# A change to a kernel

A Trainium2 kernel in raw Bass for eight cores. Each change is traced through the code before it is run; then its result is given, and at the end why.

## The inputs

From the reference program:

~~~python
kernel_name = 'mk_recurrent_d1_jaxref_1024_e88181'
def setup_inputs(seed: int = 0):
    np.random.seed(seed)
    _w = jnp.asarray
    def _L0_attn_setup():
        import jax, jax.numpy as jnp
        import numpy as np
        HEADS = 8
        KS = 4
        ST = 2
        key = jax.random.key(seed)
        k1, k2, k3, k4 = jax.random.split(key, 4)
        B, L, C = (8, 2048, 1024)
        s = C ** (-0.5)
        x = jax.random.normal(k1, (B, L, C), dtype=jnp.float32)
        w_qkv = jax.random.normal(k2, (C, 3 * C), dtype=jnp.float32) * s
        w_out = jax.random.normal(k3, (C, C), dtype=jnp.float32) * s
        b_out = jax.random.normal(k4, (C,), dtype=jnp.float32)
        return {'x': x, 'w_qkv': w_qkv, 'w_out': w_out, 'b_out': b_out}
    _L0_attn_in = _L0_attn_setup()
    def _L0_ffn_setup():
        import jax, jax.numpy as jnp
        import numpy as np
        import math
        BETA = 0.9
        THRESHOLD = 1.0
        NUM_STEPS = 5
        ALPHA = 2.0
        @jax.custom_vjp
        def spike_fn(u):
            return (u > 0).astype(u.dtype)
        def _spike_fwd(u):
            return (spike_fn(u), u)
        def _spike_bwd(u, g):
            s = jnp.pi / 2.0 * ALPHA * u
            return (g * (ALPHA / 2.0) / (1.0 + s * s),)
        spike_fn.defvjp(_spike_fwd, _spike_bwd)
        key = jax.random.key(seed)
        k1, k2, k3 = jax.random.split(key, 3)
        n_embd = 1024
        x = jax.random.normal(k1, (4, 2048, n_embd), dtype=jnp.float32)
        W_fc = jax.random.normal(k2, (4 * n_embd, n_embd), dtype=jnp.float32) / math.sqrt(n_embd)
        W_proj = jax.random.normal(k3, (n_embd, 4 * n_embd), dtype=jnp.float32) / math.sqrt(4 * n_embd)
        return {'x': x, 'W_fc': W_fc, 'W_proj': W_proj}
    _L0_ffn_in = _L0_ffn_setup()
    _d = {
        "L0_attn_x": _L0_attn_in["x"],
        "L0_attn_w_qkv": _L0_attn_in["w_qkv"],
        "L0_attn_w_out": _L0_attn_in["w_out"],
        "L0_attn_b_out": _L0_attn_in["b_out"],
        "L0_ffn_W_fc": _L0_ffn_in["W_fc"],
        "L0_ffn_W_proj": _L0_ffn_in["W_proj"],
    }
    _x0 = _d["L0_attn_x"]
    _d["L0_attn_x"] = jax.random.normal(jax.random.fold_in(jax.random.key(seed), 1), (8, 4096, 1024), dtype=_x0.dtype)
    del _x0
    return _d
~~~

## The kernel

This version passes the check below.

~~~python
import contextlib
import numpy as np
import ml_dtypes
import concourse.bass as bass
import concourse.mybir as mybir
from concourse.bass_utils import run_bass_kernel_spmd
F32 = mybir.dt.float32
BF16 = mybir.dt.bfloat16
AF = mybir.ActivationFunctionType
ALU = mybir.AluOpType
AX = mybir.AxisListType
BF = ml_dtypes.bfloat16
L = 4096
C = 1024
NH = 8
FF = 4096
NS = 8
NT = 32
NA = 33
RING = 1024 + 128
SCALE = 1.0 / 32.0
EPS = 1e-5
NEG = -1.0e30
THS = (0.24419428096993973, 0.4639691338428854, 0.6861859295255306,
       0.9059607823984763, 1.0839784132255623)
def build_consts():
    band = np.zeros((128, 128), np.float32)
    away = np.full((128, 128), NEG, np.float32)
    wneg = np.full((128, 2, 8), NEG, np.float32)
    for p in range(128):
        m = p // 2
        for w in range(2):
            for key in range(2 * m - 2 + 2 * w, 2 * m + 2 + 2 * w):
                wneg[p, w, key % 8] = 0.0
                if 0 <= key < 128:
                    band[p, key] = 1.0
                    away[p, key] = 0.0
    cb = np.concatenate([np.eye(128, dtype=np.float32), band, away], axis=1).astype(BF)
    cf = np.zeros((128, 32), np.float32)
    cf[:, 0:16] = wneg.reshape(128, 16)
    cf[:, 16] = EPS
    cf[:, 18] = 1.0
    cf[0:2, 18] = 0.0
    cf[:, 19] = 1.0
    cf[126:128, 19] = 0.0
    cf[:, 20] = 2.0
    cf[0:2, 20] = 1.0
    cf[:, 21] = 2.0
    cf[126:128, 21] = 1.0
    return cb, cf
def super_of(i):
    return min(i // 4, NS - 1)
def ring_col(i):
    s = super_of(i)
    if 124 * i >= 512 * s:
        return 512 * (s % 2) + 124 * i - 512 * s
    return 512 * ((s - 1) % 2) + 124 * i - 512 * (s - 1)
def dup_width(s):
    return 128 - 16 * s
FILL = {28: 2, 29: 4, 30: 3, 31: 3, 32: 3}
EARLY = range(29, NA)
def dense_order():
    first = [("qk", 0, h) for h in range(16)] + [("v", i, nh) for i in range(4) for nh in range(2)]
    before, after, fc = [], [], 0
    for i in range(NA):
        s, j = i // 4, i % 4
        now = [("v", i + 4, nh) for nh in range(2)] if i + 4 < NA else []
        if s + 1 < NS:
            now += [("qk", s + 1, 4 * j + h) for h in range(4)]
        now += [("fc", 0, fc + k) for k in range(FILL.get(i, 0))]
        fc += FILL.get(i, 0)
        before.append(now)
        after.append([("o", i - 2, nh) for nh in range(2)] if i >= 2 else [])
    last = [("fc", 0, fc)] + [("o", NT - 1, nh) for nh in range(2)]
    rest = [("fc", 0, n) for n in range(fc + 1, 32)] + [("fc", s, n) for s in range(1, NS) for n in range(32)]
    return first, before, after, last, rest
FIRST, BEFORE, AFTER, LAST, REST = dense_order()
DENSE = FIRST + [g for i in range(NA) for g in BEFORE[i] + AFTER[i]] + LAST + REST
DENSE_AT = {g: n for n, g in enumerate(DENSE)}
COUNT, _done = [], {"act": 0, "dve": 0}
for _kind, _w, _p in DENSE:
    _e = "dve" if _kind == "o" else "act"
    _done[_e] += 1
    COUNT.append((_e, _done[_e]))
def done_with(g):
    return DENSE_AT[g] + 1
def evacuated(g):
    return COUNT[DENSE_AT[g]][1]
def turn_xn(t):
    return t + 1 if t < 8 else 2 * (t - 8) + 10
def turn_p(i):
    return 2 * i + 9 if i < 24 else 57 + (i - 24)
def build_program():
    nc = bass.Bass("TRN2", target_bir_lowering=False)
    x_d = nc.dram_tensor("x", [L, C], F32, kind="ExternalInput").ap()
    wqkv_d = nc.dram_tensor("w_qkv", [C, 3 * C], F32, kind="ExternalInput").ap()
    wout_d = nc.dram_tensor("w_out", [C, C], F32, kind="ExternalInput").ap()
    bout_d = nc.dram_tensor("b_out", [128, C], F32, kind="ExternalInput").ap()
    wfcT_d = nc.dram_tensor("w_fcT", [C, FF], F32, kind="ExternalInput").ap()
    wprojT_d = nc.dram_tensor("w_projT", [FF, C], F32, kind="ExternalInput").ap()
    out_d = nc.dram_tensor("out", [L, C], F32, kind="ExternalOutput").ap()
    xn_sc = nc.dram_tensor("xn_sc", [NS, 128, 8 * 512], BF16, kind="Internal").ap()
    st_sc = nc.dram_tensor("st_sc", [L, C], BF16, kind="Internal").ap()
    wfc_sc = nc.dram_tensor("wfc_sc", [C, FF // 2], BF16, kind="Internal").ap()
    wpr_sc = nc.dram_tensor("wpr_sc", [FF, C], BF16, kind="Internal").ap()
    cb_np, cf_np = build_consts()
    cb_h = nc.inline_tensor(cb_np, "c_bf")
    cf_h = nc.inline_tensor(cf_np, "c_f32")
    SB_BASE = 16448
    A = {}
    def sb(name, shape, dtype, off):
        A[name] = nc.alloc_sbuf_tensor_at(name, shape, dtype, offset=SB_BASE + off)
    sb("cb", [128, 384], BF16, 211072)
    sb("cf", [128, 32], F32, 512)
    sb("zero", [128, 1], F32, 512 + 4 * 24)
    nc.const_aps.register(F32, 0.0, A["zero"].ap())
    sb("wq", [128, 8 * 3 * C], BF16, 1024)
    sb("wo", [128, 8 * C], BF16, 50176)
    sb("fcA", [128, 4 * FF], BF16, 66560)
    sb("xs", [128, 8 * C], F32, 66560)
    sb("xt", [128, 3 * C], F32, 99328)
    sb("xnb", [128, 2 * C], BF16, 111616)
    sb("qr", [128, NH * RING], BF16, 115712)
    sb("kr", [128, NH * RING], BF16, 134144)
    sb("xnT", [128, 8 * RING], BF16, 152576)
    sb("vr", [128, 5 * C], BF16, 171008)
    sb("pw", [128, 1024], BF16, 185344)
    sb("pwT", [128, 2 * 1024], BF16, 187392)
    sb("oT", [128, NH * 512], BF16, 191488)
    sb("stt", [128, 2 * C], BF16, 199680)
    sb("bo", [128, C], F32, 203776)
    sb("cc", [128, 64], F32, 207872)
    sb("cw", [128, 128], F32, 208128)
    sb("ce", [128, 128], F32, 208640)
    sb("cg", [128, 128], F32, 209152)
    sb("cm", [128, 16], F32, 209664)
    sb("cz", [128, 16], F32, 209728)
    sb("cr", [128, 16], F32, 209792)
    sb("cp", [128, 64], BF16, 209856)
    sb("bn", [128, 2 * 12], F32, 209984)
    sb("mv", [128, 2 * 4], F32, 210080)
    sb("fcB", [128, 4 * FF], BF16, 1024)
    sb("hsb", [128, 32 * 512], BF16, 33792)
    sb("xnc", [128, 2 * 4096], BF16, 99328)
    sb("prA", [128, 16 * C], BF16, 115712)
    sb("prB", [128, 16 * C], BF16, 148480)
    sb("hrl", [128, 4 * 512], BF16, 181248)
    sb("xi", [128, 3 * C], F32, 185344)
    sb("sti", [128, 2 * C], BF16, 197632)
    sb("acc", [128, 2 * C], BF16, 201728)
    sb("gsb", [128, 2 * C], BF16, 205824)
    pD = [nc.alloc_psum_tensor("pD%d" % b, [128, 512], F32) for b in range(3)]
    pS = nc.alloc_psum_tensor("pS", [128, 1024], F32)
    pT = nc.alloc_psum_tensor("pT", [128, 1024], BF16)
    pO = nc.alloc_psum_tensor("pO", [128, 1024], F32)
    pY = (pS[:, 0:512], pS[:, 512:1024], pO[:, 0:512], pO[:, 512:1024])
    eye, band, away = A["cb"][:, 0:128], A["cb"][:, 128:256], A["cb"][:, 256:384]
    qr = A["qr"][:].rearrange("p (h c) -> p h c", h=NH)
    kr = A["kr"][:].rearrange("p (h c) -> p h c", h=NH)
    xnT = A["xnT"][:].rearrange("p (k c) -> p k c", k=8)
    oT = A["oT"][:].rearrange("p (h c) -> p h c", h=NH)
    stack = contextlib.ExitStack()
    def sem(name):
        return stack.enter_context(nc.semaphore("s_" + name))
    d_c, d_bo, d_wo, d_fa, d_fb, d_cf, d_cp = (
        sem("d_" + n) for n in ("c", "bo", "wo", "fa", "fb", "cf", "cp"))
    d_x0 = [sem("d_x0%d" % n) for n in range(8)]
    d_w = [sem("d_w%d" % n) for n in range(6)]
    d_x = [sem("d_x%d" % n) for n in range(3)]
    d_xs = [sem("d_xs%d" % n) for n in range(2)]
    d_st = [sem("d_st%d" % n) for n in range(2)]
    d_p = [sem("d_p%d" % n) for n in range(4)]
    d_xn = [sem("d_xn%d" % n) for n in range(2)]
    d_i = [sem("d_i%d" % n) for n in range(3)]
    d_s = [sem("d_s%d" % n) for n in range(2)]
    d_o = [sem("d_o%d" % n) for n in range(3)]
    p_d, p_s, p_t, p_o, p_y = (sem("p_" + n) for n in ("d", "s", "t", "o", "y"))
    a_w, a_d, a_e, a_ln, a_rs, a_pt, a_ot, a_g = (
        sem("a_" + n) for n in ("w", "d", "e", "ln", "rs", "pt", "ot", "g"))
    v_me, v_d, v_va, v_xn, v_xt, v_sm, v_cd, v_pw, v_dup, v_h, v_ac, v_ot = (
        sem("v_" + n) for n in ("me", "d", "va", "xn", "xt", "sm", "cd", "pw", "dup", "h", "ac", "ot"))
    PIECES = (range(18, 27), range(16, 18), range(0, 16), range(27, 32))
    FC_FIRST = [fc for piece in PIECES for fc in piece]
    def fc_order(s):
        return FC_FIRST if s == 0 else list(range(32))
    def x_tile(t):
        return A["xs"][:, C * t: C * t + C] if t < 8 else A["xt"][:, C * ((t - 8) % 3): C * ((t - 8) % 3) + C]
    def x_landed(t):
        return (d_x0[t], 16) if t < 8 else (d_x[(t - 8) % 3], 16 * ((t - 8) // 3 + 1))
    def tensor_engine(E):
        def dense(g):
            n = DENSE_AT[g]
            kind, w, part = g
            bank = pD[n % 3]
            if n >= 3:
                who, cnt = COUNT[n - 3]
                E.wait_ge(a_d if who == "act" else v_d, cnt)
            for kc in range(8):
                if kind == "qk":
                    if kc == 0 and w == 0 and part % 4 == 0:
                        E.wait_ge(d_w[part // 4], 16)
                    if kc == 0 and part == 0:
                        E.wait_ge(v_xt, 4 * w + 4)
                    base = 3 * C * kc + 128 * part
                    c0 = 512 * (w % 2)
                    mm = E.matmul(bank[:], A["wq"][:, base: base + 128], xnT[:, kc, c0: c0 + 512],
                                  start=(kc == 0), stop=(kc == 7))
                elif kind == "v":
                    if kc == 0 and w == 0:
                        E.wait_ge(d_w[4 + part], 16)
                    if kc == 0 and part == 0:
                        E.wait_ge(v_xt, 4 * super_of(w) + 4)
                    base = 3 * C * kc + 2 * C + 512 * part
                    c0 = ring_col(w)
                    mm = E.matmul(bank[:], xnT[:, kc, c0: c0 + 128], A["wq"][:, base: base + 512],
                                  start=(kc == 0), stop=(kc == 7))
                elif kind == "fc":
                    if kc == 0 and part == 0:
                        E.wait_ge(d_xn[w % 2], 16 * (w // 2 + 1))
                    if kc == 0 and w == 0 and part in (0, 16):
                        E.wait_ge(d_fa if part == 0 else d_fb, 64)
                    w0 = 2048 * kc + 128 * (part % 16)
                    x0 = 4096 * (w % 2) + 512 * kc
                    mm = E.matmul(bank[:], A["fcA" if part < 16 else "fcB"][:, w0: w0 + 128],
                                  A["xnc"][:, x0: x0 + 512], start=(kc == 0), stop=(kc == 7))
                else:
                    if kc == 0 and w == 0 and part == 0:
                        E.wait_ge(d_wo, 16)
                    if kc == 0 and part == 0:
                        E.wait_ge(a_ot, w + 2)
                    base = C * kc + 512 * part
                    c0 = 128 * w % 512
                    mm = E.matmul(bank[:], oT[:, kc, c0: c0 + 128], A["wo"][:, base: base + 512],
                                  start=(kc == 0), stop=(kc == 7))
            mm.then_inc(p_d, 1)
        def turn_xn_tile(t):
            E.wait_ge(v_xn, t + 1)
            if 1 <= t < 8:
                E.wait_ge(v_xt, t)
            elif t >= 8:
                E.wait_ge(a_pt, t - 8 + 1)
            for c in range(8):
                c0 = C * (t % 2) + 128 * c
                mm = E.transpose(pT[:, 128 * c: 128 * (c + 1)], A["xnb"][:, c0: c0 + 128], eye)
            mm.then_inc(p_t, 1)
        def scores(i):
            s, c0 = super_of(i), ring_col(i)
            E.wait_ge(a_d, evacuated(("qk", s, 15)))
            if i % 8 == 0 and 8 <= i < 32:
                E.wait_ge(v_dup, i // 8)
            if i > 0:
                E.wait_ge(v_sm, i)
            for h in range(NH):
                mm = E.matmul(pS[:, 128 * h: 128 * (h + 1)], qr[:, h, c0: c0 + 128], kr[:, h, c0: c0 + 128],
                              start=True, stop=True)
            mm.then_inc(p_s, 1)
        def turn_weights(i):
            E.wait_ge(v_pw, i + 1)
            if i + 7 < NT:
                E.wait_ge(v_xt, i + 8)
            else:
                E.wait_ge(a_pt, i)
            for h in range(NH):
                mm = E.transpose(pT[:, 128 * h: 128 * (h + 1)], A["pw"][:, 128 * h: 128 * (h + 1)], eye)
            mm.then_inc(p_t, 1)
        def attend(i):
            E.wait_ge(a_pt, i + 1)
            E.wait_ge(a_d, evacuated(("v", i, 1)))
            if i > 0:
                E.wait_ge(a_ot, i)
            for h in range(NH):
                v0 = C * (i % 5) + 128 * h
                w0 = 1024 * (i % 2) + 128 * h
                mm = E.matmul(pO[:, 128 * h: 128 * (h + 1)], A["vr"][:, v0: v0 + 128],
                              A["pwT"][:, w0: w0 + 128], start=True, stop=True)
            mm.then_inc(p_o, 1)
        E.wait_ge(d_c, 32)
        for t in range(4):
            turn_xn_tile(t)
        for n, g in enumerate(FIRST):
            dense(g)
            if n in (17, 19, 21, 23):
                turn_xn_tile(4 + (n - 17) // 2)
        scores(0)
        for i in range(NA):
            for g in BEFORE[i]:
                dense(g)
            turn_weights(i)
            if i + 1 in EARLY:
                scores(i + 1)
            for g in AFTER[i]:
                dense(g)
            if i + 8 < NT:
                turn_xn_tile(i + 8)
            attend(i)
            if i + 1 < NA and i + 1 not in EARLY:
                scores(i + 1)
        for g in LAST:
            dense(g)
        for s in range(NS):
            for g in REST:
                if g[1] == s:
                    dense(g)
            for tt in range(4):
                for nh in range(2):
                    m = 8 * s + 2 * tt + nh
                    if m >= 4:
                        E.wait_ge(v_ac, m - 3)
                    for k, fc in enumerate(fc_order(s)):
                        if m % 8 == 0:
                            E.wait_ge(v_h, 32 * s + (fc + 1 if s > 0 else max(fc_order(0)[:k + 1]) + 1))
                        if m == 0:
                            for n, piece in enumerate(PIECES):
                                if fc == piece[0]:
                                    E.wait_ge(d_p[n], 16)
                        h0 = 512 * fc + 128 * tt
                        w0 = C * (fc % 16) + 512 * nh
                        mm = E.matmul(pY[m % 4], A["hsb"][:, h0: h0 + 128],
                                      A["prA" if fc < 16 else "prB"][:, w0: w0 + 512],
                                      start=(k == 0), stop=(k == 31))
                    mm.then_inc(p_y, 1)
    def scalar_engine(E):
        def evacuate(g):
            n = DENSE_AT[g]
            kind, w, part = g
            E.wait_ge(p_d, n + 1)
            if kind == "qk":
                if part == 0 and w >= 2:
                    E.wait_ge(p_s, 4 * (w - 1) + 1)
                dst = (qr if part < 8 else kr)[:, part % 8, 512 * (w % 2): 512 * (w % 2) + 512]
            elif kind == "fc":
                if 32 * w + part >= 4:
                    E.wait_ge(v_h, 32 * w + part - 3)
                dst = A["hrl"][:, 512 * (part % 4): 512 * (part % 4) + 512]
            else:
                if part == 0 and w >= 5:
                    E.wait_ge(p_o, w - 4)
                c0 = C * (w % 5) + 512 * part
                dst = A["vr"][:, c0: c0 + 512]
            E.activation(dst, pD[n % 3][:], AF.Relu if kind == "fc" else AF.Copy).then_inc(a_d, 1)
        def rstd(t):
            mv = A["mv"][:, 4 * (t % 2): 4 * (t % 2) + 4]
            E.wait_ge(v_va, t + 1)
            E.activation(mv[:, 2:3], mv[:, 1:2], AF.Ln, bias=A["cf"][:, 16:17]).then_inc(a_ln, 1)
            E.wait_ge(a_ln, t + 1)
            E.activation(mv[:, 3:4], mv[:, 2:3], AF.Exp, scale=-0.5).then_inc(a_rs, 1)
        def take_xn(t):
            E.wait_ge(p_t, turn_xn(t))
            E.activation(xnT[:, :, 128 * t: 128 * t + 128], pT[:].rearrange("p (k c) -> p k c", k=8),
                         AF.Copy).then_inc(v_xt, 1)
        def exps(i):
            E.wait_ge(v_cd, i + 1)
            E.activation(A["ce"][:], A["cw"][:], AF.Exp, scale=SCALE).then_inc(a_e, 1)
        def take_weights(i):
            E.wait_ge(p_t, turn_p(i))
            if i >= 2:
                E.wait_ge(p_o, i - 1)
            w0 = 1024 * (i % 2)
            E.activation(A["pwT"][:, w0: w0 + 1024], pT[:], AF.Copy).then_inc(a_pt, 1)
        def take_output(i):
            lo = 0 if i == 0 else 2
            hi = 128 if i == NA - 1 else 126
            t0, t1 = 124 * i + lo, 124 * i + hi
            E.wait_ge(p_o, i + 1)
            old = (t1 - 1 - 512) // 128
            if old >= 0:
                E.wait_ge(p_d, done_with(("o", old, 1)))
            src = pO[:].rearrange("p (h c) -> p h c", h=NH)
            cut = min(t1, 512 * (t0 // 512 + 1))
            take = E.activation(oT[:, :, t0 % 512: t0 % 512 + cut - t0], src[:, :, lo: lo + cut - t0], AF.Copy)
            if cut < t1:
                take = E.activation(oT[:, :, 0: t1 - cut], src[:, :, lo + cut - t0: hi], AF.Copy)
            take.then_inc(a_ot, 1)
        E.wait_ge(d_c, 32)
        E.activation(A["mv"][:, 7:8], A["cf"][:, 18:19], AF.Ln, bias=A["cf"][:, 16:17]).then_inc(a_w, 1)
        rstd(0)
        E.wait_ge(a_w, 1)
        rstd(1)
        for t in range(4):
            take_xn(t)
            if t < 2:
                rstd(t + 2)
        for n, g in enumerate(FIRST):
            evacuate(g)
            if n in (15, 17, 19, 21):
                rstd(4 + (n - 15) // 2)
        for i in range(NA):
            if i in EARLY:
                exps(i)
            if i > 0:
                take_output(i - 1)
            if i not in EARLY:
                evacuate(BEFORE[i][0])
                exps(i)
            for n, g in enumerate(BEFORE[i][0 if i in EARLY else 1:]):
                if n == 4 and 0 < i and i + 10 < NT:
                    rstd(i + 10)
                evacuate(g)
            if i == 0:
                rstd(8)
            take_weights(i)
            if i == 0:
                rstd(9)
                rstd(10)
        take_output(NA - 1)
        for g in LAST:
            if g[0] == "fc":
                evacuate(g)
        def gate(tt):
            E.wait_ge(v_ac, 2 * tt + 2)
            if tt >= 2:
                E.wait_ge(v_ot, tt - 1)
            g0 = C * (tt % 2)
            E.activation(A["gsb"][:, g0: g0 + C], A["acc"][:, g0: g0 + C], AF.Silu, scale=0.2).then_inc(a_g, 1)
        for s in range(NS):
            for g in REST:
                if g[1] != s:
                    continue
                evacuate(g)
                if g[2] == 3 and s > 0:
                    gate(4 * s - 1)
            for tt in range(3):
                gate(4 * s + tt)
        gate(4 * NS - 1)
    def vector_engine(E):
        me = [0]
        def own(instr):
            me[0] += 1
            return instr.then_inc(v_me, 1)
        def statistics(t):
            b = A["bn"][:, 12 * (t % 2): 12 * (t % 2) + 12]
            mv = A["mv"][:, 4 * (t % 2): 4 * (t % 2) + 4]
            E.wait_ge(*x_landed(t))
            E.bn_stats(b[:, 0:6], x_tile(t)[:, 0:512])
            own(E.bn_stats(b[:, 6:12], x_tile(t)[:, 512:1024]))
            E.wait_ge(v_me, me[0])
            E.bn_aggr(mv[:, 0:2], b).then_inc(v_va, 1)
        def normalise(t):
            mv = A["mv"][:, 4 * (t % 2): 4 * (t % 2) + 4]
            E.wait_ge(a_rs, t + 1)
            if t >= 2:
                E.wait_ge(p_t, turn_xn(t - 2))
            E.tensor_scalar(A["xnb"][:, C * (t % 2): C * (t % 2) + C], x_tile(t),
                            mv[:, 0:1], mv[:, 3:4], ALU.subtract, ALU.mult).then_inc(v_xn, 1)
        def take_xn(t):
            s, j = t // 4, t % 4
            E.wait_ge(p_t, turn_xn(t))
            if s >= 2 and j == 0:
                E.wait_ge(p_d, done_with(("v", 4 * (s - 1), 1)))
                E.wait_ge(d_xs[s % 2], 16 * (s // 2))
            src = pT[:].rearrange("p (k c) -> p k c", k=8)
            if s >= 2 and s % 2 == 0 and j == 0:
                E.tensor_copy(xnT[:, :, 1024: 1024 + dup_width(s)], src[:, :, 0: dup_width(s)])
            c0 = 512 * (s % 2) + 128 * j
            E.tensor_copy(xnT[:, :, c0: c0 + 128], src).then_inc(v_xt, 1)
        def ring_heads(s):
            n = dup_width(s)
            E.wait_ge(a_d, evacuated(("qk", s, 15)))
            E.tensor_copy(qr[:, :, 1024: 1024 + n], qr[:, :, 0:n])
            E.tensor_copy(kr[:, :, 1024: 1024 + n], kr[:, :, 0:n]).then_inc(v_dup, 1)
        def compact(i):
            E.wait_ge(p_s, i + 1)
            scored = pS[:].rearrange("p (h j) -> p h j", h=NH)
            own(E.tensor_tensor(scored, scored, away.unsqueeze(1).broadcast_to([128, NH, 128]), ALU.add))
            E.wait_ge(v_me, me[0])
            E.tensor_reduce(A["cc"][:].rearrange("p (h b) -> p h b", h=NH),
                            pS[:].rearrange("p (h a b) -> p h b a", h=NH, b=8),
                            AX.X, ALU.max).then_inc(v_sm, 1)
            E.wait_ge(v_sm, i + 1)
            cw = A["cw"][:].rearrange("p (w h b) -> p w h b", w=2, h=NH)
            own(E.tensor_tensor(
                cw, A["cc"][:].rearrange("p (h b) -> p h b", h=NH).unsqueeze(1).broadcast_to([128, 2, NH, 8]),
                A["cf"][:, 0:16].rearrange("p (w b) -> p w b", w=2).unsqueeze(2).broadcast_to([128, 2, NH, 8]),
                ALU.add))
            E.wait_ge(v_me, me[0])
            flat = A["cw"][:].rearrange("p (g b) -> p g b", b=8)
            own(E.tensor_reduce(A["cm"][:], flat, AX.X, ALU.max))
            E.wait_ge(v_me, me[0])
            E.tensor_tensor(flat, flat, A["cm"][:].unsqueeze(2).broadcast_to([128, 16, 8]),
                            ALU.subtract).then_inc(v_cd, 1)
        def spread(i):
            ce = A["ce"][:].rearrange("p (g b) -> p g b", b=8)
            E.wait_ge(a_e, i + 1)
            own(E.tensor_reduce(A["cz"][:], ce, AX.X, ALU.add))
            E.wait_ge(v_me, me[0])
            own(E.reciprocal(A["cr"][:], A["cz"][:]))
            E.wait_ge(v_me, me[0])
            if i == 0 or i == NA - 1:
                r0, f = (0, 18) if i == 0 else (8, 19)
                own(E.tensor_scalar(A["cr"][:, r0: r0 + 8], A["cr"][:, r0: r0 + 8], A["cf"][:, f: f + 1],
                                    None, ALU.mult))
                E.wait_ge(v_me, me[0])
            own(E.tensor_tensor(A["cg"][:].rearrange("p (g b) -> p g b", b=8), ce,
                                A["cr"][:].unsqueeze(2).broadcast_to([128, 16, 8]), ALU.mult))
            E.wait_ge(v_me, me[0])
            own(E.tensor_tensor(A["cp"][:], A["cg"][:, 0:64], A["cg"][:, 64:128], ALU.add))
            E.wait_ge(v_me, me[0])
            if i > 0:
                E.wait_ge(p_t, turn_p(i - 1))
            E.tensor_tensor(
                A["pw"][:].rearrange("p (h a b) -> p h a b", h=NH, b=8),
                A["cp"][:].rearrange("p (h b) -> p h b", h=NH).unsqueeze(2).broadcast_to([128, NH, 16, 8]),
                band.rearrange("p (a b) -> p a b", b=8).unsqueeze(1).broadcast_to([128, NH, 16, 8]),
                ALU.mult).then_inc(v_pw, 1)
        def add_bias(t, nh):
            n = DENSE_AT[("o", t, nh)]
            E.wait_ge(p_d, n + 1)
            if nh == 0 and t >= 2:
                E.wait_ge(d_st[t % 2], 16 * (t // 2))
            times = A["cf"][:, 20:21] if t == 0 else A["cf"][:, 21:22] if t == NT - 1 else 2.0
            c0 = C * (t % 2) + 512 * nh
            E.scalar_tensor_tensor(A["stt"][:, c0: c0 + 512], A["bo"][:, 512 * nh: 512 * nh + 512], times,
                                   pD[n % 3][:], ALU.mult, ALU.add).then_inc(v_d, 1)
        def square(n):
            E.wait_ge(a_d, evacuated(("fc", n // 32, n % 32)))
            h0, c0 = 512 * (n % 4), 512 * (n % 32)
            hr = A["hrl"][:, h0: h0 + 512]
            E.tensor_tensor(A["hsb"][:, c0: c0 + 512], hr, hr, ALU.mult).then_inc(v_h, 1)
        statistics(0)
        statistics(1)
        for t in range(2):
            normalise(t)
            statistics(t + 2)
        normalise(2)
        normalise(3)
        for t in range(4, 8):
            statistics(t)
            normalise(t)
            if t > 4:
                take_xn(t - 1)
        take_xn(7)
        E.wait_ge(d_c, 32)
        for i in range(NA):
            compact(i)
            if i in EARLY:
                for _k, t, nh in AFTER[i - 1]:
                    add_bias(t, nh)
            spread(i)
            if i == 0:
                statistics(8)
                normalise(8)
                statistics(9)
                normalise(9)
                statistics(10)
            for kind, _s, fc in BEFORE[i]:
                if kind == "fc":
                    square(fc)
            if 1 <= i and i + 10 < NT:
                statistics(i + 10)
            if 1 <= i and i + 9 < NT:
                normalise(i + 9)
            if i == 2:
                E.wait_ge(d_bo, 16)
            if i + 1 not in EARLY:
                for _k, t, nh in AFTER[i]:
                    add_bias(t, nh)
            if i + 8 < NT:
                take_xn(i + 8)
            if i % 8 == 7 and i < 24:
                ring_heads(i // 4 + 1)
        for kind, t, part in LAST:
            if kind == "fc":
                square(part)
            else:
                add_bias(t, part)
        def spikes(m):
            tt, nh = m // 2, m % 2
            ah = A["acc"][:, C * (tt % 2) + 512 * nh: C * (tt % 2) + 512 * nh + 512]
            E.wait_ge(p_y, m + 1)
            if tt >= 2:
                E.wait_ge(a_g, tt - 1)
            own(E.tensor_single_scalar(ah, pY[m % 4], THS[0], ALU.is_gt))
            for k in range(1, 5):
                E.wait_ge(v_me, me[0])
                step = E.scalar_tensor_tensor(ah, pY[m % 4], THS[k], ah, ALU.is_gt, ALU.add)
                if k < 4:
                    own(step)
            step.then_inc(v_ac, 1)
        def finish(tt):
            g = A["gsb"][:, C * (tt % 2): C * (tt % 2) + C]
            xi = A["xi"][:, C * (tt % 3): C * (tt % 3) + C]
            E.wait_ge(a_g, tt + 1)
            E.wait_ge(d_s[tt % 2], 16 * (tt // 2 + 1))
            own(E.tensor_tensor(g, A["sti"][:, C * (tt % 2): C * (tt % 2) + C], g, ALU.mult))
            E.wait_ge(v_me, me[0])
            E.wait_ge(d_i[tt % 3], 16 * (tt // 3 + 1))
            E.tensor_tensor(xi, xi, g, ALU.add).then_inc(v_ot, 1)
        for s in range(NS):
            for kind, _s, fc in REST:
                if _s == s:
                    square(32 * s + fc)
                    if fc == 5 and s > 0:
                        finish(4 * s - 1)
            if s == 0:
                E.wait_ge(d_st[0], 16 * (NT // 2))
                E.wait_ge(d_st[1], 16 * (NT // 2))
            for tt in range(4):
                spikes(8 * s + 2 * tt)
                if tt > 0:
                    finish(4 * s + tt - 1)
                spikes(8 * s + 2 * tt + 1)
        finish(4 * NS - 1)
    def sync_engine(E):
        E.dma_start(A["cb"][:], cb_h.ap()).then_inc(d_c, 16)
        E.dma_start(A["cf"][:], cf_h.ap()).then_inc(d_c, 16)
        def load_x(t):
            E.dma_start(x_tile(t), x_d[128 * t: 128 * (t + 1), :]).then_inc(x_landed(t)[0], 16)
        def store_st(t):
            E.wait_ge(v_d, evacuated(("o", t, 1)))
            E.dma_start(st_sc[128 * t: 128 * (t + 1), :], A["stt"][:, C * (t % 2): C * (t % 2) + C]).then_inc(
                d_st[t % 2], 16)
        for t in range(4):
            load_x(t)
        for t in range(4, 8):
            if t % 2 == 0:
                E.wait_ge(d_w[3 + (t - 4) // 2], 16)
            load_x(t)
        def store_xn(s):
            E.wait_ge(v_xt, 4 * s + 4)
            E.dma_start(xn_sc[s, :, :].rearrange("p (k c) -> p k c", k=8),
                        xnT[:, :, 512 * (s % 2): 512 * (s % 2) + 512]).then_inc(
                d_xs[s % 2], 16)
        E.wait_ge(d_w[5], 16)
        for t in range(8, 11):
            load_x(t)
        E.dma_start(A["bo"][:], bout_d).then_inc(d_bo, 16)
        store_xn(0)
        for t in range(8, NT):
            if t + 3 < NT:
                E.wait_ge(v_xn, t + 1)
                load_x(t + 3)
            if t % 4 == 0:
                store_xn(t // 4 - 1)
            if t >= 11:
                store_st(t - 11)
        store_xn(NS - 1)
        def load_xn(s):
            E.dma_start(A["xnc"][:, 4096 * (s % 2): 4096 * (s % 2) + 4096], xn_sc[s, :, :]).then_inc(d_xn[s % 2], 16)
        def load_in(tt):
            E.dma_start(A["xi"][:, C * (tt % 3): C * (tt % 3) + C], x_d[128 * tt: 128 * (tt + 1), :]).then_inc(
                d_i[tt % 3], 16)
            E.dma_start(A["sti"][:, C * (tt % 2): C * (tt % 2) + C], st_sc[128 * tt: 128 * (tt + 1), :]).then_inc(
                d_s[tt % 2], 16)
        def store_out(tt):
            E.wait_ge(v_ot, tt + 1)
            E.dma_start(out_d[128 * tt: 128 * (tt + 1), :], A["xi"][:, C * (tt % 3): C * (tt % 3) + C]).then_inc(
                d_o[tt % 3], 16)
        E.wait_ge(d_xs[0], 16 * (NS // 2))
        E.wait_ge(d_xs[1], 16 * (NS // 2))
        load_xn(0)
        load_xn(1)
        for t in range(NT - 11, NT):
            store_st(t)
        E.wait_ge(d_st[0], 16 * (NT // 2))
        E.wait_ge(d_st[1], 16 * (NT // 2))
        load_in(0)
        load_in(1)
        for tt in range(NT):
            store_out(tt)
            if tt + 2 < NT:
                if tt >= 1:
                    E.wait_ge(d_o[(tt - 1) % 3], 16 * ((tt - 1) // 3 + 1))
                load_in(tt + 2)
            if tt % 4 == 0 and tt // 4 + 2 < NS:
                E.wait_ge(p_d, done_with(("fc", tt // 4, 31)))
                load_xn(tt // 4 + 2)
        for n in range(3):
            E.wait_ge(d_o[n], 16 * len(range(n, NT, 3)))
    def gpsimd_engine(E):
        wq3 = A["wq"][:].rearrange("p (k c) -> p k c", k=8)
        src = wqkv_d.rearrange("(k p) c -> p k c", p=128)
        E.wait_ge(d_x0[2], 16)
        for n in range(6):
            E.dma_start(wq3[:, :, 512 * n: 512 * (n + 1)], src[:, :, 512 * n: 512 * (n + 1)]).then_inc(d_w[n], 16)
        E.dma_start(A["wo"][:].rearrange("p (k c) -> p k c", k=8),
                    wout_d.rearrange("(k p) c -> p k c", p=128)).then_inc(d_wo, 16)
        def step_begins(i):
            E.wait_ge(p_d, done_with(BEFORE[i][0]))
        fc_src = wfcT_d.rearrange("(k p) c -> p k c", p=128)
        fc_sc = wfc_sc.rearrange("(k p) c -> p k c", p=128)
        pr_src = wprojT_d.rearrange("(f p) c -> p f c", p=128)
        pr_sc = wpr_sc.rearrange("(f p) c -> p f c", p=128)
        fcA = A["fcA"][:].rearrange("p (k c) -> p k c", k=8)
        fcB = A["fcB"][:].rearrange("p (k c) -> p k c", k=8)
        prA = A["prA"][:].rearrange("p (f c) -> p f c", f=16)
        prB = A["prB"][:].rearrange("p (f c) -> p f c", f=16)
        E.wait_ge(v_xn, 8)
        for b in range(4):
            step_begins(b)
            E.dma_start(fcA[:, 2 * b: 2 * b + 2, :], fc_src[:, 2 * b: 2 * b + 2, 0: FF // 2]).then_inc(d_fa, 16)
        for b in range(8):
            step_begins(4 + b)
            k0, c0 = 2 * (b // 2), 1024 * (b % 2)
            E.dma_start(fc_sc[:, k0: k0 + 2, c0: c0 + 1024],
                        fc_src[:, k0: k0 + 2, FF // 2 + c0: FF // 2 + c0 + 1024]).then_inc(d_cf, 16)
        for b in range(16):
            step_begins(12 + b)
            E.dma_start(pr_sc[:, 2 * b: 2 * b + 2, :], pr_src[:, 2 * b: 2 * b + 2, :]).then_inc(d_cp, 16)
        E.wait_ge(p_d, done_with(("v", NA - 1, 1)))
        E.wait_ge(d_cf, 16 * 8)
        for b in range(4):
            E.dma_start(fcB[:, 2 * b: 2 * b + 2, :], fc_sc[:, 2 * b: 2 * b + 2, :]).then_inc(d_fb, 16)
        E.wait_ge(d_cp, 16 * 16)
        def load_pr(n):
            f0, f1 = PIECES[n][0], PIECES[n][-1] + 1
            dst = prA[:, f0: f1, :] if f1 <= 16 else prB[:, f0 - 16: f1 - 16, :]
            E.dma_start(dst, pr_sc[:, f0: f1, :]).then_inc(d_p[n], 16)
        E.wait_ge(d_xs[0], 16 * (NS // 2))
        E.wait_ge(d_xs[1], 16 * (NS // 2))
        load_pr(0)
        E.wait_ge(p_s, NA)
        load_pr(1)
        load_pr(2)
        E.wait_ge(p_o, NA)
        load_pr(3)
    block = stack.enter_context(nc.Block())
    block.tensor(tensor_engine)
    block.vector(vector_engine)
    block.scalar(scalar_engine)
    block.sync(sync_engine)
    block.gpsimd(gpsimd_engine)
    stack.close()
    return nc
_CACHE = {}
def kernel(L0_attn_x, L0_attn_w_qkv, L0_attn_w_out, L0_attn_b_out,
           L0_ffn_W_fc, L0_ffn_W_proj):
    x = np.ascontiguousarray(np.asarray(L0_attn_x, np.float32))
    wqkv = np.ascontiguousarray(np.asarray(L0_attn_w_qkv, np.float32))
    wout = np.ascontiguousarray(np.asarray(L0_attn_w_out, np.float32))
    bout = np.ascontiguousarray(np.broadcast_to(np.asarray(L0_attn_b_out, np.float32).reshape(1, C), (128, C)))
    wfcT = np.ascontiguousarray(np.asarray(L0_ffn_W_fc, np.float32).T)
    wprojT = np.ascontiguousarray(np.asarray(L0_ffn_W_proj, np.float32).T)
    B = x.shape[0]
    if "nc" not in _CACHE:
        _CACHE["nc"] = build_program()
    nc = _CACHE["nc"]
    in_maps = [{"x": x[b], "w_qkv": wqkv, "w_out": wout, "b_out": bout,
                "w_fcT": wfcT, "w_projT": wprojT} for b in range(B)]
    res = run_bass_kernel_spmd(nc, in_maps, core_ids=list(range(B)))
    return np.stack([res.results[b]["out"] for b in range(B)], axis=0)
~~~

## The check

Each version is built for the chip and then run in the instruction-level simulator with its race detector on. The run must end, and the outputs must be finite and agree with the reference within bounds. A version can fail by a data race, a semaphore race, a deadlock, NaN or inf, wrong values, a read of memory that it has not written, or a refusal by the build. The simulator fills memory that was never written with NaN and refuses most reads of bytes that still belong to an earlier tile.

## Change 1, to the kernel above

~~~diff
--- before.py
+++ after.py
@@ -90,6 +90,7 @@
     return t + 1 if t < 8 else 2 * (t - 8) + 10
 def turn_p(i):
     return 2 * i + 9 if i < 24 else 57 + (i - 24)
+LAST_COLUMNS = ((0, 512), (512, 768), (768, 1024))
 def build_program():
     nc = bass.Bass("TRN2", target_bir_lowering=False)
     x_d = nc.dram_tensor("x", [L, C], F32, kind="ExternalInput").ap()
@@ -274,6 +275,13 @@
                 mm = E.matmul(pO[:, 128 * h: 128 * (h + 1)], A["vr"][:, v0: v0 + 128],
                               A["pwT"][:, w0: w0 + 128], start=True, stop=True)
             mm.then_inc(p_o, 1)
+        def last_half(tt):
+            for piece, bank in enumerate((pY[3], pY[0])):
+                for fc in range(32):
+                    w0 = C * (fc % 16) + 512 + 256 * piece
+                    mm = E.matmul(bank[:, 0:256], A["hsb"][:, 512 * fc + 128 * tt: 512 * fc + 128 * tt + 128],
+                                  A["prA" if fc < 16 else "prB"][:, w0: w0 + 256], start=(fc == 0), stop=(fc == 31))
+                mm.then_inc(p_y, 1)
         E.wait_ge(d_c, 32)
         for t in range(4):
             turn_xn_tile(t)
@@ -306,6 +314,9 @@
                     m = 8 * s + 2 * tt + nh
                     if m >= 4:
                         E.wait_ge(v_ac, m - 3)
+                    if m == 2 * NT - 1:
+                        last_half(tt)
+                        continue
                     for k, fc in enumerate(fc_order(s)):
                         if m % 8 == 0:
                             E.wait_ge(v_h, 32 * s + (fc + 1 if s > 0 else max(fc_order(0)[:k + 1]) + 1))
@@ -421,7 +432,10 @@
                     gate(4 * s - 1)
             for tt in range(3):
                 gate(4 * s + tt)
-        gate(4 * NS - 1)
+        for piece, (c0, c1) in enumerate(LAST_COLUMNS):
+            E.wait_ge(v_ac, 2 * NT - 1 + piece)
+            E.wait_ge(v_ot, NT - 2)
+            E.activation(A["gsb"][:, C + c0: C + c1], A["acc"][:, C + c0: C + c1], AF.Silu, scale=0.2).then_inc(a_g, 1)
     def vector_engine(E):
         me = [0]
         def own(instr):
@@ -563,16 +577,17 @@
                 square(part)
             else:
                 add_bias(t, part)
-        def spikes(m):
+        def spikes(m, y=None, c0=0, cols=512):
             tt, nh = m // 2, m % 2
-            ah = A["acc"][:, C * (tt % 2) + 512 * nh: C * (tt % 2) + 512 * nh + 512]
-            E.wait_ge(p_y, m + 1)
+            y = pY[m % 4] if y is None else y
+            a0 = C * (tt % 2) + 512 * nh + c0
+            ah = A["acc"][:, a0: a0 + cols]
             if tt >= 2:
                 E.wait_ge(a_g, tt - 1)
-            own(E.tensor_single_scalar(ah, pY[m % 4], THS[0], ALU.is_gt))
+            own(E.tensor_single_scalar(ah, y, THS[0], ALU.is_gt))
             for k in range(1, 5):
                 E.wait_ge(v_me, me[0])
-                step = E.scalar_tensor_tensor(ah, pY[m % 4], THS[k], ah, ALU.is_gt, ALU.add)
+                step = E.scalar_tensor_tensor(ah, y, THS[k], ah, ALU.is_gt, ALU.add)
                 if k < 4:
                     own(step)
             step.then_inc(v_ac, 1)
@@ -582,6 +597,16 @@
             E.wait_ge(a_g, tt + 1)
             E.wait_ge(d_s[tt % 2], 16 * (tt // 2 + 1))
             own(E.tensor_tensor(g, A["sti"][:, C * (tt % 2): C * (tt % 2) + C], g, ALU.mult))
+            E.wait_ge(v_me, me[0])
+            E.wait_ge(d_i[tt % 3], 16 * (tt // 3 + 1))
+            E.tensor_tensor(xi, xi, g, ALU.add).then_inc(v_ot, 1)
+        def finish_piece(piece):
+            tt, (c0, c1) = NT - 1, LAST_COLUMNS[piece]
+            g = A["gsb"][:, C * (tt % 2) + c0: C * (tt % 2) + c1]
+            xi = A["xi"][:, C * (tt % 3) + c0: C * (tt % 3) + c1]
+            E.wait_ge(a_g, NT + piece)
+            E.wait_ge(d_s[tt % 2], 16 * (tt // 2 + 1))
+            own(E.tensor_tensor(g, A["sti"][:, C * (tt % 2) + c0: C * (tt % 2) + c1], g, ALU.mult))
             E.wait_ge(v_me, me[0])
             E.wait_ge(d_i[tt % 3], 16 * (tt // 3 + 1))
             E.tensor_tensor(xi, xi, g, ALU.add).then_inc(v_ot, 1)
@@ -595,11 +620,21 @@
                 E.wait_ge(d_st[0], 16 * (NT // 2))
                 E.wait_ge(d_st[1], 16 * (NT // 2))
             for tt in range(4):
-                spikes(8 * s + 2 * tt)
+                m = 8 * s + 2 * tt
+                E.wait_ge(p_y, m + 1)
+                spikes(m)
                 if tt > 0:
                     finish(4 * s + tt - 1)
-                spikes(8 * s + 2 * tt + 1)
-        finish(4 * NS - 1)
+                if m + 1 < 2 * NT - 1:
+                    E.wait_ge(p_y, m + 2)
+                    spikes(m + 1)
+        E.wait_ge(p_y, 2 * NT)
+        spikes(2 * NT - 1, pY[3][:, 0:256], 0, 256)
+        finish_piece(0)
+        E.wait_ge(p_y, 2 * NT + 1)
+        spikes(2 * NT - 1, pY[0][:, 0:256], 256, 256)
+        finish_piece(1)
+        finish_piece(2)
     def sync_engine(E):
         E.dma_start(A["cb"][:], cb_h.ap()).then_inc(d_c, 16)
         E.dma_start(A["cf"][:], cf_h.ap()).then_inc(d_c, 16)
@@ -655,7 +690,7 @@
         E.wait_ge(d_st[1], 16 * (NT // 2))
         load_in(0)
         load_in(1)
-        for tt in range(NT):
+        for tt in range(NT - 1):
             store_out(tt)
             if tt + 2 < NT:
                 if tt >= 1:
@@ -664,8 +699,13 @@
             if tt % 4 == 0 and tt // 4 + 2 < NS:
                 E.wait_ge(p_d, done_with(("fc", tt // 4, 31)))
                 load_xn(tt // 4 + 2)
+        tt = NT - 1
+        for piece, (c0, c1) in enumerate(LAST_COLUMNS):
+            E.wait_ge(v_ot, NT + piece)
+            E.dma_start(out_d[128 * tt: 128 * (tt + 1), c0: c1],
+                        A["xi"][:, C * (tt % 3) + c0: C * (tt % 3) + c1]).then_inc(d_o[tt % 3], 16)
         for n in range(3):
-            E.wait_ge(d_o[n], 16 * len(range(n, NT, 3)))
+            E.wait_ge(d_o[n], 16 * (len(range(n, NT, 3)) + (2 if n == tt % 3 else 0)))
     def gpsimd_engine(E):
         wq3 = A["wq"][:].rearrange("p (k c) -> p k c", k=8)
         src = wqkv_d.rearrange("(k p) c -> p k c", p=128)
~~~

### Trace

1. The hunks, in order.
- `LAST_COLUMNS` = (0,512), (512,768), (768,1024): a module constant.
- `last_half(tt)` on the tensor engine: two 256-column accumulation groups into `pY[3]` and `pY[0]`, each incrementing `p_y`.
- The matmul loop: at m == 63 it calls `last_half(tt)` and continues.
- Scalar: `gate(31)` becomes three gates that wait for `v_ac` 63, 64, 65.
- `spikes` takes a bank, column offset and width, and loses its `p_y` wait.
- `finish` is re-printed by the diff; `finish_piece` is new.
- The vector main loop gains `p_y` waits; the tail runs two spike pieces and three finish pieces.
- Sync: `store_out` for 31 tiles, then three piece stores; the final `d_o` wait is raised.

2. PE at m = 63 (s=7, tt=3, nh=1). Before the branch, `E.wait_ge(v_ac, m - 3)` gives v_ac >= 60, meaning spikes 0..59 are done. Bank `pY[3]` was last used by m=59 (59 % 4 = 3), which was spike number 60. That bank is free.
Bank `pY[0]` was last used by m=60 (60 % 4 = 0). Its spike gives v_ac = 61. Does anything make the second piece wait for v_ac >= 61? `last_half` contains no wait at all. The second group starts after the first 32 matmuls of 256 columns, with only v_ac >= 60 known.

3. What else could order spikes(60) before PE's write of `pY[0]`? PE order in the last slab is m=60 (wait v_ac 57), 61 (wait 58), 62 (wait 59), 63 (wait 60). No later PE wait names v_ac 61. `v_h` waits sit only at m % 8 == 0, that is m=56. So none of PE's waits implies the spikes of m=60.
Vector order: spikes(60) at tt=2 (m=60), then finish(29), spikes(61), spikes(62), finish(30), tail. spikes(60) waits `p_y` 61 and reads `pY[0]` five times, its last step incrementing v_ac to 61. PE waits for 60, which is fired by spikes(59), immediately before spikes(60) in vector order.

4. Is v_ac >= 60 able to hold while spikes(60) still reads? Yes: spikes(59) ends, v_ac is 60, and spikes(60) then begins. PE may pass the wait at once and issue 32 matmuls into `pY[3]`, then 32 into `pY[0]`. In time, if PE is ahead of the vector engine by the full four banks, the gap is 32 matmuls of N=256 at about 110 ns, near 3.5 µs, against five 512-column PSUM reads, each at 1x near 0.6 to 0.7 µs plus waits: about 3.5 µs too. If PE is the slow engine, spikes(60) finishes long before. Steady state: one m takes PE 32 x 216 ns = 6.9 µs and vector 3.5 µs plus half a finish, so PE is the limiter and in time the bank is free. Timing is not ordering, though; a race detector that follows semaphores sees a PE write to `pY[0]` with no edge from the vector reads of m=60.

5. Could an indirect chain give the edge? PE's semaphores at this point are v_ac, v_h, d_p, d_fb, d_xn, p_d related a_d and v_d waits. The last a_d / v_h waits are before m=56. None follows spikes(60). PE's own p_y for m=62 does not need spikes(60) either, since its wait is v_ac >= 59. So the write of `pY[0][:, 0:256]` with start=True is unordered with the reads `E.scalar_tensor_tensor(ah, pY[m % 4], THS[k], ah, ...)` for m=60. It is a race by bytes (columns 0..255 of `pS`) and by bank, and the Trainium skill's PSUM page says two engines in one bank and quadrant at once is an error and asks for a semaphore guard by bank.

6. Second bank, first piece: `pY[3]` columns 0..255, vector reads of m=59 ordered by v_ac >= 60. Closed.

7. p_y counts: m = 0..62 give 63; pieces give 64 and 65. Vector tail waits `2 * NT` = 64 and 65. In the loop, at m=62 it waits 63; `m + 1 < 63` is false for m=62, so spikes(63) is skipped. Right.

8. Vector v_ac: spikes(62) gives 63, pieces 64 and 65. Gate piece 0 waits 2*32 - 1 + 0 = 63, covering acc columns 0..511 of tile 31. Pieces 1 and 2 wait 64 and 65, matching columns 512..767 and 768..1023. `a_g` is 31 after gate(30), then 32, 33, 34; `finish_piece` waits 32 + piece. Gate piece waits `v_ot` >= 30, so finish(29), the last user of that `gsb` half, is done. `spikes` for tt=31 waits a_g >= 30, i.e. gate(29) has read that `acc` half. Right.

9. Does gate(30), issued in the slab loop, still precede? `for tt in range(3): gate(4 * s + tt)` at s=7 gives 28, 29, 30; it waits v_ac 62. Yes. finish(30) waits a_g 31 and runs inside the vector loop after spikes(62): v_ac 62 is available from spikes(61), so no cycle. The finish pieces follow spike pieces whose PE work needs only v_ac 60: no deadlock.

10. Stores: `v_ot` after finish(30) is 31; pieces give 32, 33, 34 and sync waits 32 + piece. tt=31 uses `xi` slot 1 and `d_o[1]`; range(1,32,3) holds 11, plus 2 makes 13 increments. Ten earlier stores (1..28) were awaited at tt up to 29 through `(tt - 1) % 3`, with 28 awaited at tt=29 before load_in(31). Three piece stores share one semaphore, but the only wait on it afterwards is for the full total, so no partial fill can satisfy it.

11. In the loop `store_out(tt)` to 30, `tt + 2 < NT` reaches load_in(31) at tt=29. `sti` slot 1 for 31 loads after v_ot 30, finish(29) being its last reader. Fine.

12. Operands: 256 fp32 columns fit a bank; `prB` offset max C*15+768+256 = 16384 is its end. The h0 index 512*fc+128*tt matches the old one. Legal and in bounds.

13. Weighing: everything counts out except the second piece of `last_half`, which writes bank `pY[0]` after a wait for v_ac 60 while the reader of that bank, spikes(60), signals 61. The missing edge exists in every schedule, so a detector that judges by ordering should report it; only one that needs actual overlap in time would let it through, since PE is the slower engine there. Values would most likely be right. The forecast is a data race on PSUM.

Verdict before the run: it fails with a data race (chance of passing: 10 in 100).

### Result

The version failed with a data race.

~~~text
PsumBankConflict: PSUM bank conflict (core 0): PE WRITE(pS) and the earlier DVE READ(pS) both use PSUM bank 3, partitions 0-31, and nothing orders them: the earlier instruction is DVE instruction #1180 and engine PE is only synchronized with DVE instructions through #1175.
Prior Instruction I-11087 : DVE TensorScalarPtr out=[dt.bfloat16@acc_79_set:[[2048, 128], [1, 512]]] in=[dt.float32@pS_set:[[1024, 128], [1, 512]], 1.0839784132255623, dt.bfloat16@acc_79_set:[[2048, 128], [1, 512]]] op0=AluOpType.is_gt reverse0=False op1=AluOpType.add reverse1=False apply_transpose=False is_tensor_scalar_addr=False is_scalar_tensor_tensor=True is_tensor_tensor_scan=False negate_second_output=False  update:S[s_v_ac]++1
Current Instruction I-8509 :  PE Matmult out=[dt.float32@pS_set:[[1024, 128], [1, 256]]] in=[dt.bfloat16@prA_74_set+768:[[16384, 128], [1, 256]], dt.bfloat16@hsb_72_set+384:[[16384, 128], [1, 128]]] start_tensor_calc=True stop_tensor_calc=False tile_size=(128, 128) tile_position=(0, 0) 
~~~

## Trying a fix

Steps 2 to 5 found this fault. PE's write to `pS` bank 3, with `prA` offset 768 and `hsb` offset 384, opens piece 1; DVE #1180 is the final threshold of m=60. PE is synchronized only through #1175, as `v_ac` 60 gives; it needs 61.

~~~diff
--- before.py
+++ after.py
@@ -278,4 +278,5 @@
         def last_half(tt):
             for piece, bank in enumerate((pY[3], pY[0])):
+                E.wait_ge(v_ac, 2 * NT - 4 + piece)
                 for fc in range(32):
                     w0 = C * (fc % 16) + 512 + 256 * piece
~~~

The waits are 60 for `pY[3]` and 61 for `pY[0]`, so each bank's last reader finishes before its rewrite. Count 61 comes from the spikes of m=60, which need only `p_y` 61 and `a_g` 29, both independent of `last_half`, so no cycle arises. Memory use and increments stay unchanged. The remaining risk is a second fault in the split gates, finishes or stores; their recounted totals agree. Chance of passing: 93 in 100.

The patched version passed the check.

The run confirms that count 61 before the `pY[0]` piece cures the fault, though not on a chip, where it was not run. No part of the change is given up, and the only overlap lost is that of the racing bank accesses. For piece 0 the new wait repeats the 60 already taken. "need only `p_y` 61 and `a_g` 29" is false: `spikes(60)` also waits for `v_me`, which the vector engine itself raises.

## Why change 1 failed

Before the change, each m filled one bank, `pY[m % 4]`, and `E.wait_ge(v_ac, m - 3)` covered the spikes of m - 4, the last reader of that same bank. The code's four-bank rotation sets the rule: a group that starts in a bank must be ordered after that bank's last reader. On a chip the Trainium skill's PSUM page says an overlap raises `PSUM_COLLISION` and corrupts the reads; nothing but timing prevents it in the failing version.

The trace in hindsight. The trace's forecast was right, and by the right cause. Steps 2, 3 and 5 decided it: `v_ac` 60 covers the reader of `pY[3]` but not that of `pY[0]`, and no other tensor-engine wait follows `spikes(60)`.

One sentence of step 5 is false: "The last a_d / v_h waits are before m=56" holds for `a_d`, but the last `v_h` waits stand inside m = 56, as step 3 says; they still come before `spikes(60)`, so the conclusion stands.

Step 9's "needs only v_ac 60" describes the failing version; in the patched version the second piece needs 61, which `spikes(60)` gives before the vector engine reaches its tail, so there is still no deadlock.

The timing in step 4 is an estimate and carries no weight in the result. The counts of steps 7 to 11 are consistent with the patched version's pass.

To carry over. When one unit of work in a bank rotation is split into pieces that use further banks, check for each piece that the wait before it covers the last reader of that piece's own bank, not only the first piece's.
